# A change to a kernel

A Trainium2 kernel in Tile. Each change is traced through the code before it is run; then its result is given, and at the end why.

## The inputs

The reference program's inputs, by name, type and shape:

~~~text
x: float32 [2, 1024, 256]
ctx_1024: float32 [2, 77, 256]
mask_BxSxS2_ik1: int32 [2, 1024, 77]
L0_attn_Wq: float32 [256, 256]
L0_attn_Wk: float32 [256, 256]
L0_attn_Wv: float32 [256, 256]
L0_attn_rel_table: float32 [511, 16]
L0_attn_gamma: float32 [256]
L0_attn_beta: float32 [256]
L0_xattn_Wq: float32 [16, 256, 16]
L0_xattn_Wk: float32 [16, 256, 16]
L0_xattn_Wv: float32 [16, 256, 16]
L0_xattn_Wu: float32 [256, 256]
L0_xattn_bu: float32 [256]
L0_ffn_W1: float32 [8, 256, 1024]
L0_ffn_b1: float32 [8, 1024]
L0_ffn_W2: float32 [8, 1024, 256]
L0_ffn_b2: float32 [8, 256]
L0_ffn_gate_W: float32 [256, 8]
L0_ffn_shared_W: float32 [256, 256]
L0_ffn_shared_b: float32 [256]
L0_ffn_gamma: float32 [256]
L0_ffn_beta: float32 [256]
~~~

## The kernel

This version passes the check below. Parts that the changes do not touch are left out, as marked.

~~~python
from contextlib import ExitStack
import concourse.bass as bass
import concourse.tile as tile
from concourse import mybir
from concourse.masks import make_identity
from concourse._compat import with_exitstack
F32 = mybir.dt.float32
I32 = mybir.dt.int32
AF = mybir.ActivationFunctionType
ALU = mybir.AluOpType
AX = mybir.AxisListType
P = 128
B = 2
S = 1024
D = 256
H = 16
DH = 16
N = B * S
NT = N // P
QT = S // P
NG = 4
T2 = 77
E = 8
HID = 1024
NH = HID // P
LAG = 10
TS = 256
NTE = (2 * N + E * (TS - 1)) // TS
NS = NTE * TS // P
FLAT = 510
M_TAB = 1016
@with_exitstack
def decoder_kernel(
# ... lines 34 to 36 left out
    context: bass.AP,
    mask: bass.AP,
    a_wq: bass.AP,
    a_wk: bass.AP,
    a_wv: bass.AP,
    a_relT: bass.AP,
    a_gamma: bass.AP,
    a_beta: bass.AP,
    c_wq: bass.AP,
    c_wk: bass.AP,
    c_wv: bass.AP,
    c_wu: bass.AP,
    c_bu: bass.AP,
    f_w1: bass.AP,
# ... lines 51 to 59 left out
):
    nc = tc.nc
    const = ctx.enter_context(tc.tile_pool(name="const", bufs=1))
    small = ctx.enter_context(tc.tile_pool(name="small", bufs=4))
    work = ctx.enter_context(tc.tile_pool(name="work", bufs=2))
    psum = ExitStack()
    ctx.enter_context(psum)
    def banks(name, bufs):
        return psum.enter_context(tc.tile_pool(name=name, bufs=bufs, space=bass.MemoryType.PSUM))
    ps2, ps1 = banks("ps2a", 3), banks("ps1a", 2)
    def big(name):
        return ps2.tile([P, 2, 512], F32, tag="big", name=name)
    def one(name):
        return ps1.tile([P, 512], F32, tag="one", name=name)
    flip = [0]
    def evacuate(dst, src):
        flip[0] ^= 1
        if flip[0]:
            nc.vector.tensor_copy(dst, src)
        else:
            nc.scalar.copy(dst, src)
    dram = ctx.enter_context(tc.tile_pool(name="dram", bufs=1, space=bass.MemoryType.DRAM))
    xnd = dram.tile([N, D], F32, name="xnd")
    pairs = dram.tile([2 * N, D], F32, name="pairs")
    xs = const.tile([P, NT, D], F32, name="xs")
    xf = x.rearrange("b s d -> (b s) d")
    outf = out.rearrange("b s d -> (b s) d")
    for c in range(4):
        nc.sync.dma_start(
            out=xs[:, 4 * c : 4 * c + 4, :],
            in_=xf[512 * c : 512 * c + 512, :].rearrange("(t p) d -> p t d", p=P),
        )
    def load_rows(src, name, cols, pool=const):
        t = pool.tile([P, 2, cols], F32, name=name)
        nc.scalar.dma_start(out=t, in_=src.rearrange("(kc p) f -> p kc f", p=P))
        return t
    def load_bcast(src, name):
        t = const.tile([P, D], F32, name=name)
        nc.gpsimd.dma_start(out=t, in_=src.rearrange("(o d) -> o d", o=1).to_broadcast([P, D]))
        return t
    ident = const.tile([P, P], F32, name="ident")
    make_identity(nc, ident)
    own, extra, use = [], [], []
    i32 = ident.rearrange("p (g r) -> p g r", r=32)
    for i in range(2):
        rows = [const.tile([P, 1], F32, name=f"{n}{i}") for n in ("own", "extra", "use")]
        nc.vector.tensor_reduce(rows[0], i32[:, :, DH * i : DH * i + DH], AX.XY, ALU.add)
        nc.vector.tensor_reduce(rows[1], i32[:, :, DH * (1 - i)], AX.X, ALU.add)
        nc.vector.tensor_tensor(rows[2], rows[0], rows[1], ALU.add)
        for all_, row in zip((own, extra, use), rows):
            all_.append(row)
    nhalf = const.tile([P, NT], F32, name="nhalf")
    nc.gpsimd.memset(nhalf, -0.5)
    def norm_scale(mv, n, eps):
        r = small.tile([P, NT], F32, tag="rstd", name="rstd")
        nc.vector.tensor_scalar(r[:, :n], mv[:, :, 1], eps, None, ALU.add)
        nc.gpsimd.tensor_tensor(r[:, :n], r[:, :n], nhalf[:, :n], ALU.pow)
        return r
    def stats(src, n):
        st = small.tile([P, NT, 6], F32, tag="bnst", name="bnst")
        mv = small.tile([P, NT, 2], F32, tag="bnmv", name="bnmv")
        for t in range(n):
            nc.vector.bn_stats(st[:, t, :], src[:, t, :])
            nc.vector.bn_aggr(mv[:, t, :], st[:, t, :])
        return mv[:, :n, :]
    def normalized(c, live=None):
        src = xs[:, 4 * c : 4 * c + 4, :]
        mv = stats(src, 4)
        r = norm_scale(mv, 4, 1e-5)
        if live is not None:
            nc.vector.tensor_tensor(r[:, :4], r[:, :4], live, ALU.mult)
        xn = work.tile([P, 4, D], F32, tag="xn", name="xn")
        for t in range(4):
            nc.vector.tensor_scalar(
                xn[:, t, :], src[:, t, :], mv[:, t, 0:1], r[:, t : t + 1], ALU.subtract, ALU.mult
            )
        return xn
    def transposed(xn, dst):
        pt = big("pxT")
        for kc in range(2):
            for t in range(4):
                nc.tensor.transpose(
                    pt[:, kc, t * P : (t + 1) * P], xn[:, t, kc * P : (kc + 1) * P], ident
                )
        evacuate(dst, pt)
    def normalized_T(c, dst):
        transposed(normalized(c), dst)
    def add_rows(c, row):
        src = xs[:, 4 * c : 4 * c + 4, :]
        nc.gpsimd.tensor_tensor(src, src, row.unsqueeze(1).to_broadcast([P, 4, D]), ALU.add)
    def affine_residual(o, dst, c, gamma, eps):
        mv = stats(o, 4)
        r = norm_scale(mv, 4, eps)
        for t in range(4):
            nc.vector.scalar_tensor_tensor(
                o[:, t, :], o[:, t, :], mv[:, t, 0:1], gamma, ALU.subtract, ALU.mult
            )
        for t in range(4):
            nc.vector.scalar_tensor_tensor(
                dst[:, t, :], o[:, t, :], r[:, t : t + 1], xs[:, 4 * c + t, :], ALU.mult, ALU.add
            )
    xnT = const.tile([P, 2, N], F32, name="xnT")
    keep = ExitStack()
    kp = keep.enter_context(tc.tile_pool(name="keep", bufs=1))
    bias_o = kp.tile([P, B, QT, D], F32, name="bias_o")
    att = ExitStack()
    at1 = att.enter_context(tc.tile_pool(name="at1", bufs=1))
    at2 = att.enter_context(tc.tile_pool(name="at2", bufs=2))
    first = ExitStack()
    fst = first.enter_context(tc.tile_pool(name="fst", bufs=1))
    wv = load_rows(a_wv, "wv", D, fst)
    wqk = {}
    for name, src in (("wq", a_wq), ("wk", a_wk)):
        raw = load_rows(src, f"{name}raw", D, fst)
        w = at1.tile([P, 2, 2, 4, 2, DH], F32, name=f"{name}2")
        for kc in range(2):
            for G in range(2):
                nc.gpsimd.tensor_copy(
                    w[:, kc, G],
                    raw[:, kc, P * G : P * G + P].rearrange("p (i h d) -> p h i d", i=2, h=4),
                )
        wqk[name] = w.rearrange("p kc g h i d -> p kc (g h i d)")
    gamma_a = load_bcast(a_gamma, "gamma_a")
    beta_a = load_bcast(a_beta, "beta_a")
    def load_heads(src, name, pool):
        t = pool.tile([P, 2, H, DH], F32, name=name)
        for kc in range(2):
            nc.sync.dma_start(
                out=t[:, kc, :, :], in_=src[:, kc * P : (kc + 1) * P, :].rearrange("h p k -> p h k")
            )
        return t.rearrange("p kc h k -> p kc (h k)")
    cx = fst.tile([P, B, D], F32, name="cx")
    for b in range(B):
        nc.sync.dma_start(out=cx[:T2, b, :], in_=context[b])
    mk = fst.tile([P, NT, T2], I32, name="mk")
    nc.sync.dma_start(out=mk, in_=mask.rearrange("b (t p) k -> p (b t) k", p=P))
    cwk = load_heads(c_wk, "cwk", fst)
    cwv = load_heads(c_wv, "cwv", fst)
    cwq = load_heads(c_wq, "cwq", const)
    cwu = const.tile([P, 2, D], F32, name="cwu")
    nc.sync.dma_start(out=cwu, in_=c_wu.rearrange("(kc p) f -> p kc f", p=P))
    bu = load_bcast(c_bu, "bu")
    fgw = load_rows(f_gate, "fgw", E)
    tab = fst.tile([P, M_TAB], F32, name="tab")
    rows = fst.tile([16, FLAT + 8], F32, name="rows")
    nc.scalar.dma_start(out=rows[:, : FLAT + 1], in_=a_relT)
    nc.vector.tensor_copy(
        rows[:, FLAT + 1 :], rows[:, FLAT : FLAT + 1].to_broadcast([16, 7])
    )
    for a in range(8):
        nc.gpsimd.dma_start(
            out=tab[16 * a : 16 * a + 16, : FLAT + 1], in_=rows[:, a : a + FLAT + 1]
        )
    nc.vector.tensor_copy(
        tab[:, FLAT + 1 :], tab[:, FLAT : FLAT + 1].to_broadcast([P, M_TAB - FLAT - 1])
    )
    vaug = at1.tile([P, QT, H, 32, B], F32, name="vaug")
    nc.gpsimd.memset(vaug, 0.0)
    nc.gpsimd.memset(vaug.rearrange("p k h r b -> p (k h) r b")[:, :, DH, :], 1.0)
    shifts = {}
    for i in range(2):
        for qb in range(2):
            m = at1.tile([P, 4, NG, 32], F32, name=f"shift{i}{qb}")
            nc.gpsimd.memset(m, 0.0)
            shifts[i, qb] = m
    for c in range(4):
        normalized_T(c, xnT[:, :, 512 * c : 512 * c + 512])
        add_rows(c, beta_a)
        b, k0 = c // 2, 4 * (c % 2)
        pv = big("pv").rearrange("p a (t f) -> p (a t) f", f=D)
        for t in range(4):
            for kc in range(2):
                nc.tensor.matmul(
                    pv[:, t, :],
                    lhsT=xnT[:, kc, (4 * c + t) * P : (4 * c + t + 1) * P],
                    rhs=wv[:, kc, :],
# ... lines 236 to 238 left out
        evacuate(
            vaug[:, k0 : k0 + 4, :, 0:DH, b],
            pv.rearrange("p t (h d) -> p t h d", h=H),
        )
    pf = one("pflat")
    for kt in range(QT):
        nc.tensor.matmul(
            pf,
            lhsT=tab[:, FLAT : FLAT + P],
            rhs=vaug[:, kt, :, 0:DH, :],
            start=(kt == 0),
            stop=(kt == QT - 1),
        )
    pf = pf.rearrange("p (h d b) -> p h d b", b=B, d=DH)
    for g in range(NG):
        if 960 - 64 * (4 * g + 3) >= FLAT:
            for b in range(B):
                evacuate(
                    bias_o[:, b, :, 64 * g : 64 * g + 64].rearrange(
                        "p t (h d) -> p t h d", h=4
                    ),
                    pf[:, 4 * g : 4 * g + 4, :, b].unsqueeze(1).to_broadcast([P, QT, 4, DH]),
                )
            continue
        pb = big("pb")
        bT = fst.tile([P, S], F32, tag="bT", name="bT", bufs=2)
        bq = bT.rearrange("p (qd qm) -> p qd qm", qm=16)
        for half in range(2):
            flat = 960 - 64 * (4 * g + 3) + 512 * half >= FLAT
            for kt in range(QT):
                for hh in range(4):
                    h = 4 * g + hh
                    m0 = FLAT if flat else 8 * kt + 960 - 64 * h + 512 * half
                    nc.tensor.matmul(
                        pb[32 * hh : 32 * hh + 32, half, : 1 if flat else 512],
                        lhsT=vaug[:, kt, h, 0:DH, :].rearrange("p d b -> p (d b)"),
                        rhs=tab[:, m0 : m0 + (1 if flat else 512)],
                        start=(kt == 0),
                        stop=(kt == QT - 1),
                    )
            src = (
                pb[:, half, 0:1].unsqueeze(2).to_broadcast([P, 64, 8])
                if flat
                else pb[:, half, :].rearrange("p (m r) -> p r m", r=64)[:, ::-1, :]
            )
            evacuate(bq[:, :, 8 * half : 8 * half + 8], src)
        pbt = big("pbt").rearrange("p a (t f) -> p (a t) f", f=P)
        for qt in range(QT):
            nc.tensor.transpose(pbt[:, qt, :], bT[:, qt * P : (qt + 1) * P], ident)
        pbt = pbt.rearrange("p t (h d b) -> p t h d b", h=4, b=B)
        for b in range(B):
            evacuate(
                bias_o[:, b, :, 64 * g : 64 * g + 64].rearrange("p t (h d) -> p t h d", h=4),
                pbt[:, :, :, :, b],
            )
    mb = const.tile([P, NT, T2], F32, name="mb")
    live = const.tile([P, NT], F32, name="live")
    nc.vector.tensor_scalar(mb, mk, 0, -1000000000.0, ALU.is_equal, ALU.mult)
    nc.vector.tensor_reduce(live, mb, AX.X, ALU.max)
    nc.vector.tensor_scalar(live, live, 0.0, None, ALU.is_ge)
    hsel = const.tile([P, 4], F32, name="hsel")
    nc.vector.tensor_reduce(
        hsel, ident.rearrange("p (a j r) -> p j a r", a=2, j=4), AX.XY, ALU.add
    )
    nc.vector.tensor_scalar(hsel, hsel, 0.25, None, ALU.mult)
    cxT = fst.tile([P, 2, B, T2], F32, name="cxT")
    pc = big("pc")
    for kc in range(2):
        for b in range(B):
            nc.tensor.transpose(
                pc[:, kc, b * T2 : (b + 1) * T2],
                cx[:T2, b, kc * P : (kc + 1) * P],
                ident[:T2, :T2],
            )
    evacuate(cxT.rearrange("p kc b t -> p kc (b t)"), pc[:, :, : B * T2])
    kbd = const.tile([P, 2, B, 4, T2], F32, name="kbd")
    for G in range(2):
        pk = one("pk")
        for kc in range(2):
            nc.tensor.matmul(
                pk[:, : B * T2],
                lhsT=cwk[:, kc, P * G : P * G + P],
                rhs=cxT[:, kc, :, :].rearrange("p b t -> p (b t)"),
                start=(kc == 0),
                stop=(kc == 1),
            )
        for j in range(4):
            nc.vector.tensor_scalar(
                kbd[:, G, :, j, :],
                pk[:, : B * T2].rearrange("p (b t) -> p b t", b=B),
                hsel[:, j : j + 1],
                None,
                ALU.mult,
            )
    vx = const.tile([P, B, H, 2, DH], F32, name="vx")
    nc.gpsimd.memset(vx, 0.0)
    for b in range(B):
        pv = one("pcv")
        for kc in range(2):
            nc.tensor.matmul(
                pv[:T2, :D],
                lhsT=cxT[:, kc, b, :],
                rhs=cwv[:, kc, :],
                start=(kc == 0),
                stop=(kc == 1),
            )
        for i in range(2):
            nc.vector.tensor_copy(
                vx[:T2, b, i::2, i, :],
                pv[:T2, :D].rearrange("p (h i d) -> p i h d", i=2, d=DH)[:, i, :, :],
            )
    first.close()
    atp = att.enter_context(tc.tile_pool(name="atp", bufs=12))
    halves = [(b, g, qb) for b in range(B) for g in range(NG) for qb in range(2)]
    units = {}
    outs = {}
    def project(w, name, j):
        b, G = w // 2, w % 2
        cols = slice(512 * j, 512 * j + 512)
        pp = one("pp")
        for kc in range(2):
            nc.tensor.matmul(
                pp,
                lhsT=wqk[name][:, kc, P * G : P * G + P],
                rhs=xnT[:, kc, b * S + 512 * j : b * S + 512 * j + 512],
                start=(kc == 0),
                stop=(kc == 1),
            )
        if name == "wq":
            if j == 0:
                units[w, "q"] = at2.tile([P, S], F32, tag="qc", name=f"qc{w}")
            nc.scalar.copy(units[w, "q"][:, cols], pp)
            return
        for i in range(2):
            if j == 0:
                units[w, "k", i] = at2.tile([P, S], F32, tag=f"kT{i}", name=f"kT{i}_{w}")
            nc.vector.tensor_scalar(
                units[w, "k", i][:, cols], pp, own[i][:, 0:1], extra[i][:, 0:1], ALU.mult, ALU.add
            )
    pieces = [("wk", 0), ("wq", 0), ("wk", 1), ("wq", 1)]
    for piece in pieces:
        project(0, *piece)
    psum.close()
    ring = banks("ring", 8)
    def one(name):
        return ring.tile([P, 512], F32, tag="one", name=name)
    largest = {}
    def stream_a(n, hh):
        h, r = n // 8, n % 8
        b, g, qb = halves[h]
        if h not in largest:
            largest[h] = at2.tile([P, 4, 4, 2], F32, tag="mx", name=f"mx{h}", bufs=3)
        qt, kh = r // 2, r % 2
        s = one("sA")
        r0, q0 = 32 * hh, 512 * qb + P * qt
        nc.tensor.matmul(
            s,
            lhsT=units[h // 4, "q"][r0 : r0 + 32, q0 : q0 + P],
            rhs=units[h // 4, "k", g % 2][r0 : r0 + 32, 512 * kh : 512 * kh + 512],
            start=True,
            stop=True,
        )
        nc.vector.tensor_reduce(
            largest[h][:, qt, hh : hh + 1, kh], s, AX.X, ALU.max
        )
    shifted = {}
    def shift_queries(h):
        b, g, qb = halves[h]
        i = g % 2
        shift = shifts[i, qb]
        nc.vector.tensor_reduce(
            shift[:, :, :, DH * (1 - i)], largest.pop(h), AX.X, ALU.max, negate=True
        )
        qh = at2.tile([P, 512], F32, tag="qB", name=f"qB{h}")
        pm = one("pm")
        for t in range(4):
            nc.tensor.transpose(
                pm[:, P * t : P * t + P], shift[:, t, :, :].rearrange("p h r -> p (h r)"), ident
            )
        nc.vector.scalar_tensor_tensor(
            qh,
            units[h // 4, "q"][:, 512 * qb : 512 * qb + 512],
            use[i][:, 0:1],
            pm,
            ALU.mult,
            ALU.add,
        )
        shifted[h] = qh
    powers = {}
    def stream_b(m, hh):
        h, kt = m // 8, m % 8
        b, g, qb = halves[h]
        r0 = 32 * hh
        s = one("sB")
        nc.tensor.matmul(
            s,
            lhsT=units[h // 4, "k", g % 2][r0 : r0 + 32, kt * P : (kt + 1) * P],
            rhs=shifted[h][r0 : r0 + 32, :],
            start=True,
            stop=True,
        )
        powers[m, hh] = atp.tile([P, 512], F32, tag="pt", name="pt")
        nc.scalar.activation(powers[m, hh], s, AF.Exp, scale=1.0 / 16.0)
    sums = {}
    def times_v(m):
        h, kt = m // 8, m % 8
        b, g, qb = halves[h]
        av = one("av")
        for hh in range(4):
            nc.tensor.matmul(
                av[32 * hh : 32 * hh + 32, :],
                lhsT=vaug[:, kt, 4 * g + hh, :, b],
                rhs=powers.pop((m, hh)),
                start=True,
                stop=True,
            )
        if kt == 0:
            sums[h] = atp.tile([P, 512], F32, tag="avs", name=f"avs{h}", bufs=2)
            nc.scalar.copy(sums[h], av)
            return
        part = atp.tile([P, 512], F32, tag="part", name=f"part{m}", bufs=3)
        nc.scalar.copy(part, av)
        nc.gpsimd.tensor_tensor(sums[h], sums[h], part, ALU.add)
    def collect(h):
        b, g, qb = halves[h]
        if (b, qb) not in outs:
            outs[b, qb] = kp.tile([P, 4, D], F32, tag="o", name=f"o{b}{qb}", bufs=3)
        o, avs = outs[b, qb], sums.pop(h)
        rs = small.tile([P, 4, 4], F32, tag="rs", name="rs")
        po = one("po").rearrange("p (t f) -> p t f", f=P)
        for t in range(4):
            nc.tensor.transpose(po[:, t, :], avs[:, t * P : (t + 1) * P], ident)
        po = po.rearrange("p t (h r) -> p t h r", r=32)
        nc.vector.reciprocal(rs, po[:, :, :, DH])
        nc.vector.tensor_tensor(
            o[:, :, 64 * g : 64 * g + 64].rearrange("p t (h d) -> p t h d", h=4),
            po[:, :, :, 0:DH],
            rs.unsqueeze(3).to_broadcast([P, 4, 4, DH]),
            ALU.mult,
        )
        og = o[:, :, 64 * g : 64 * g + 64]
        nc.gpsimd.tensor_tensor(
            og, og, bias_o[:, b, 4 * qb : 4 * qb + 4, 64 * g : 64 * g + 64], ALU.add
        )
        if g == NG - 1:
            c = 2 * b + qb
            affine_residual(o, xs[:, 4 * c : 4 * c + 4, :], c, gamma_a, 1e-3)
    steps = 8 * len(halves)
    turns = [("a", 0), ("b", 1), ("a", 2), ("b", 3), ("b", 0), ("a", 1), ("b", 2), ("a", 3)]
    with tc.manual_schedule(engines={nc.tensor.engine}):
        for n in range(steps + LAG + 4):
            m = n - LAG
            w, r = n // 32, n % 32
            if w + 1 < 2 * B and r in range(12, 28, 4):
                project(w + 1, *pieces[(r - 12) // 4])
            if n % 8 == 1 and 8 < n < steps + 8:
                shift_queries(n // 8 - 1)
            for stream, hh in turns:
                if stream == "a" and n < steps:
                    stream_a(n, hh)
                if stream == "b" and 0 <= m < steps:
                    stream_b(m, hh)
            if 1 <= m <= steps:
                times_v(m - 1)
            if m % 8 == 3 and 0 < m < steps + 8 and m // 8 >= 1:
                collect(m // 8 - 1)
    att.close()
    psum.close()
    ps2, ps1 = banks("ps2", 3), banks("ps1", 2)
    def one(name):
        return ps1.tile([P, 512], F32, tag="one", name=name)
    logits = const.tile([P, NT, E], F32, name="logits")
    with tc.tile_pool(name="cr2", bufs=2) as cr2:
        qxs, probs, PTs = {}, {}, {}
        def queries(c):
            cols = slice(512 * c, 512 * c + 512)
            transposed(normalized(c, live[:, 4 * c : 4 * c + 4]), xnT[:, :, cols])
            add_rows(c, bu)
            qxs[c] = cr2.tile([P, 2, 512], F32, tag="qx", name=f"qx{c}")
            pq = big("pq")
            for G in range(2):
                for kc in range(2):
                    nc.tensor.matmul(
                        pq[:, G, :],
                        lhsT=cwq[:, kc, P * G : P * G + P],
                        rhs=xnT[:, kc, cols],
                        start=(kc == 0),
                        stop=(kc == 1),
                    )
            nc.scalar.copy(qxs[c], pq)
        def scores(i):
            c, t = i // 4, i % 4
            b = c // 2
            st = cr2.tile([P, H, T2], F32, tag="st", name=f"st{i}", bufs=4)
            off = mb[:, i, :].unsqueeze(1).unsqueeze(1).to_broadcast([P, 2, 4, T2])
            for G in range(2):
                s = big("sC")
                for f in range(2):
                    nc.tensor.matmul(
                        s[:, f, : 4 * T2],
                        lhsT=qxs[c][64 * f : 64 * f + 64, G, P * t : P * t + P],
                        rhs=kbd[64 * f : 64 * f + 64, G, b, :, :].rearrange("p j t -> p (j t)"),
# ... lines 541 to 549 left out
            cm = small.tile([P, H], F32, tag="cm", name="cm")
# ... lines 551 to 555 left out
            cs = small.tile([P, H], F32, tag="cs", name="cs")
# ... lines 557 to 560 left out
        def turn(i):
            c, t = i // 4, i % 4
            if t == 0:
                PTs[c] = cr2.tile([P, H, 512], F32, tag="PT", name=f"PT{c}")
            st = probs.pop(i)
            for G in range(2):
                pp = big("ppT").rearrange("p a (h f) -> p (a h) f", f=P)
                for h in range(8):
                    nc.tensor.transpose(pp[:T2, h, :], st[:, 8 * G + h, :], ident)
                nc.scalar.copy(
                    PTs[c][:T2, 8 * G : 8 * G + 8, P * t : P * t + P], pp[:T2, :, :]
                )
        def attend(c):
            b = c // 2
            PT = PTs.pop(c)
            oT = cr2.tile([P, 2, 512], F32, tag="oT", name=f"oT{c}")
# ... lines 577 to 636 left out
    wmoe = ctx.enter_context(tc.tile_pool(name="wmoe", bufs=3))
    with tc.tile_pool(name="ff1", bufs=1) as ff1, ExitStack() as later:
        srt = ExitStack()
        fs = srt.enter_context(tc.tile_pool(name="fs", bufs=1))
# ... lines 641 to 646 left out
        b2 = ff1.tile([E, D], F32, name="b2")
        nc.scalar.dma_start(out=b2, in_=f_b2)
        b1 = ff1.tile([E * NH, P], F32, name="b1")
        nc.scalar.dma_start(out=b1, in_=f_b1.rearrange("e (hc p) -> (e hc) p", p=P))
        b1T = ff1.tile([P, E * NH], F32, name="b1T")
# ... lines 652 to 654 left out
        rank = ff1.tile([P, E], F32, name="rank")
        for e in range(E):
            nc.gpsimd.memset(rank[:, e : e + 1], float(E - e))
        def counted(name, pattern, base, mult, shape):
            i = ff1.tile(shape, I32, name=f"{name}_i")
            nc.gpsimd.iota(i, pattern=pattern, base=base, channel_multiplier=mult)
            f = ff1.tile(shape, F32, name=name)
            nc.gpsimd.tensor_copy(f, i)
            return f
# ... lines 664 to 667 left out
        ones = ff1.tile([P, P], F32, name="ones")
        nc.gpsimd.memset(ones, 1.0)
        before = ff1.tile([P, P], F32, name="before")
# ... lines 671 to 675 left out
        def gt(name):
            return ff1.tile(shape, F32, name=name)
        def g1(name):
            return ff1.tile([P, NT], F32, name=name)
        def over(v):
            return v.unsqueeze(2).to_broadcast(shape)
# ... lines 682 to 689 left out
        hots = ff1.tile([P, 2, NT, E], F32, name="hots")
        tops = ff1.tile([P, 2, NT], F32, name="tops")
# ... lines 692 to 703 left out
        acca = ff1.tile([P, NT + 9, E], F32, name="acca")
        accb = ff1.tile([P, NT + 9, E], F32, name="accb")
        nc.gpsimd.memset(acca, 0.0)
        nc.gpsimd.memset(accb, 0.0)
        taken = ff1.tile(shape, F32, name="taken")
        nc.vector.tensor_tensor(taken, hots[:, 0], hots[:, 1], ALU.add)
        nc.vector.tensor_copy(acca[:, 9:, :], taken)
        src, dst = acca, accb
# ... lines 712 to 717 left out
        total = ff1.tile([P, E], F32, name="total")
# ... lines 719 to 725 left out
        fill8 = ff1.tile([P, E, E], F32, name="fill8")
# ... lines 727 to 732 left out
        nta = ff1.tile([P, 4 + E], F32, name="nta")
        ntb = ff1.tile([P, 4 + E], F32, name="ntb")
        ntile = ff1.tile([P, E], F32, name="ntile")
# ... lines 736 to 739 left out
        src, dst = nta, ntb
# ... lines 741 to 744 left out
        first = ff1.tile([P, E], F32, name="first")
# ... lines 746 to 749 left out
        sel = ff1.tile([P, 2, NT, E], F32, name="sel")
# ... lines 751 to 753 left out
        slot = ff1.tile([P, 2, NT], F32, name="slot")
        nc.vector.tensor_reduce(slot, sel, AX.X, ALU.add)
        slot_i = ff1.tile([P, 2, NT], I32, name="slot_i")
        part_i = ff1.tile([P, 2, 2, NT], I32, name="part_i")
        part = ff1.tile([P, 2, 2, NT], F32, name="part")
# ... lines 759 to 767 left out
        hi_hot = fs.tile([P, 2 * NT, NS], F32, name="hi_hot")
        given = fs.tile([P, 2 * NT, 2, NS], F32, name="given")
        lo_hot = fs.tile([P, 2 * NT, P], F32, name="lo_hot")
        flat = [P, 2 * NT, NS]
# ... lines 772 to 808 left out
        pair = ff1.tile([P, NS], F32, name="pair")
# ... lines 810 to 815 left out
        to_row = ff1.tile([P, NS], I32, name="to_row")
        from_row = ff1.tile([P, NS], I32, name="from_row")
        nc.vector.tensor_copy(to_row, pair)
        nc.vector.tensor_scalar(from_row, to_row, N - 1, None, ALU.bitwise_and)
        by = ff1.tile([P, NS], F32, name="by")
        nc.vector.tensor_copy(by, pinv[:, NS : 2 * NS])
        past = fs.tile([P, NTE, E], F32, name="past")
# ... lines 823 to 828 left out
        owner = ff1.tile([P, NTE], F32, name="owner")
        nc.vector.tensor_reduce(owner, past, AX.X, ALU.add)
        nc.vector.tensor_scalar(owner, owner, float(E - 1), None, ALU.min)
        owner_i = ff1.tile([P, NTE], I32, name="owner_i")
# ... lines 833 to 839 left out
        b1x = fs.tile([P, NTE, NH, E], F32, name="b1x")
# ... lines 841 to 846 left out
        b1s = ff1.tile([P, NTE, NH], F32, name="b1s")
# ... lines 848 to 853 left out
        acc = ff1.tile([P, NT, D], F32, name="acc")
# ... lines 855 to 871 left out
        def biases(c):
# ... lines 873 to 878 left out
            cT = ff1.tile([E, 4, P], F32, tag="cT", name="cT", bufs=2)
# ... lines 880 to 888 left out
        ff2 = later.enter_context(tc.tile_pool(name="ff2", bufs=2))
        def fetch(i):
            e = nc.sync.value_load(owner_i[0:1, i : i + 1], min_val=0, max_val=E - 1)
            w1 = wmoe.tile([P, 2, HID], F32, tag="w1", name=f"w1_{i}")
# ... lines 893 to 895 left out
            w2 = wmoe.tile([P, NH, D], F32, tag="w2", name=f"w2_{i}")
# ... lines 897 to 899 left out
            xg = ff2.tile([P, 2, D], F32, tag="xg", name=f"xg_{i}", bufs=3)
# ... lines 901 to 910 left out
        def first_layer(i, w1, xg):
# ... lines 912 to 917 left out
            xgT = ff2.tile([P, 2, TS], F32, tag="xgT", name=f"xgT_{i}")
            nc.vector.tensor_copy(xgT, px)
            hT = ff2.tile([P, NH, TS], F32, tag="hT", name=f"hT_{i}")
# ... lines 921 to 936 left out
        def second_layer(i, w2, hT):
            po = one("po2").rearrange("p (s f) -> p s f", s=2)
            y = ff2.tile([P, 2, D], F32, tag="y", name=f"y_{i}")
# ... lines 940 to 972 left out
        for c in range(4):
            a4 = acc[:, 4 * c : 4 * c + 4, :]
            for i in range(2):
                r0 = N * i + 512 * c
                yt = ff2.tile([P, 4, D], F32, tag="yt", name=f"yt_{c}{i}", bufs=4)
# ... lines 978 to 985 left out
_INS = [
# ... lines 987 to 992 left out
def kernel(**inputs):
# ... lines 994 to 1000 left out
    for name in _INS:
# ... lines 1002 to 1006 left out
        args.append(
            nc.dram_tensor(
# ... lines 1009 to 1011 left out
    args.append(nc.dram_tensor("out_0_dram", (B, S, D), F32, kind="ExternalOutput").ap())
# ... lines 1013 to 1017 left out
~~~

## The check

Each version is built for the chip and then run in the instruction-level simulator with its race detector on. The run must end, and the outputs must be finite and agree with the reference within bounds. A version can fail by a data race, a semaphore race, a deadlock, NaN or inf, wrong values, a read of memory that it has not written, or a refusal by the build. The simulator fills memory that was never written with NaN and refuses most reads of bytes that still belong to an earlier tile. Tile gives a tile its slot at its first write; tiles of one tag take their slots in the order in which the code first writes them, while other ready work may be reordered; a deadlock over slots is found when the kernel is built.

## Change 1, to the kernel above

~~~diff
--- before.py
+++ after.py
@@ -66,11 +66,9 @@
     ctx.enter_context(psum)
     def banks(name, bufs):
         return psum.enter_context(tc.tile_pool(name=name, bufs=bufs, space=bass.MemoryType.PSUM))
-    ps2, ps1 = banks("ps2a", 3), banks("ps1a", 2)
-    def big(name):
-        return ps2.tile([P, 2, 512], F32, tag="big", name=name)
+    ring = banks("ring", 8)
     def one(name):
-        return ps1.tile([P, 512], F32, tag="one", name=name)
+        return ring.tile([P, 512], F32, tag="one", name=name)
     flip = [0]
     def evacuate(dst, src):
         flip[0] ^= 1
@@ -84,7 +82,7 @@
     xs = const.tile([P, NT, D], F32, name="xs")
     xf = x.rearrange("b s d -> (b s) d")
     outf = out.rearrange("b s d -> (b s) d")
-    for c in range(4):
+    def load_x(c):
         nc.sync.dma_start(
             out=xs[:, 4 * c : 4 * c + 4, :],
             in_=xf[512 * c : 512 * c + 512, :].rearrange("(t p) d -> p t d", p=P),
@@ -142,8 +140,6 @@
                     pt[:, kc, t * P : (t + 1) * P], xn[:, t, kc * P : (kc + 1) * P], ident
                 )
         evacuate(dst, pt)
-    def normalized_T(c, dst):
-        transposed(normalized(c), dst)
     def add_rows(c, row):
         src = xs[:, 4 * c : 4 * c + 4, :]
         nc.gpsimd.tensor_tensor(src, src, row.unsqueeze(1).to_broadcast([P, 4, D]), ALU.add)
@@ -167,152 +163,175 @@
     at2 = att.enter_context(tc.tile_pool(name="at2", bufs=2))
     first = ExitStack()
     fst = first.enter_context(tc.tile_pool(name="fst", bufs=1))
+    def load_heads(src, name, pool, eng):
+        t = pool.tile([P, 2, H, DH], F32, name=name)
+        for kc in range(2):
+            eng.dma_start(
+                out=t[:, kc, :, :], in_=src[:, kc * P : (kc + 1) * P, :].rearrange("h p k -> p h k")
+            )
+        return t.rearrange("p kc h k -> p kc (h k)")
+    vaug = at1.tile([P, QT, H, 32, B], F32, name="vaug")
+    nc.vector.memset(vaug[:, : QT // 2], 0.0)
+    nc.gpsimd.memset(vaug[:, QT // 2 :], 0.0)
+    load_x(0)
+    raws = {name: load_rows(src, f"{name}raw", D, fst) for name, src in (("wk", a_wk), ("wq", a_wq))}
+    load_x(1)
+    cx = fst.tile([P, B, D], F32, name="cx")
+    for b in range(B):
+        nc.sync.dma_start(out=cx[:T2, b, :], in_=context[b])
+    cwk = load_heads(c_wk, "cwk", fst, nc.scalar)
+    cwv = load_heads(c_wv, "cwv", fst, nc.scalar)
     wv = load_rows(a_wv, "wv", D, fst)
+    load_x(2)
+    load_x(3)
+    mk = fst.tile([P, NT, T2], I32, name="mk")
+    nc.sync.dma_start(out=mk, in_=mask.rearrange("b (t p) k -> p (b t) k", p=P))
+    cwq = load_heads(c_wq, "cwq", const, nc.sync)
+    cwu = const.tile([P, 2, D], F32, name="cwu")
+    nc.sync.dma_start(out=cwu, in_=c_wu.rearrange("(kc p) f -> p kc f", p=P))
     wqk = {}
-    for name, src in (("wq", a_wq), ("wk", a_wk)):
-        raw = load_rows(src, f"{name}raw", D, fst)
+    for name, raw in raws.items():
         w = at1.tile([P, 2, 2, 4, 2, DH], F32, name=f"{name}2")
-        for kc in range(2):
-            for G in range(2):
+        for G in range(2):
+            for kc in range(2):
                 nc.gpsimd.tensor_copy(
                     w[:, kc, G],
                     raw[:, kc, P * G : P * G + P].rearrange("p (i h d) -> p h i d", i=2, h=4),
                 )
         wqk[name] = w.rearrange("p kc g h i d -> p kc (g h i d)")
+    nc.gpsimd.memset(vaug.rearrange("p k h r b -> p (k h) r b")[:, :, DH, :], 1.0)
+    tab = at1.tile([P, M_TAB], F32, name="tab")
+    flat_of = at1.tile([P, 1], F32, name="flat_of")
+    for a in range(8):
+        nc.scalar.dma_start(out=flat_of[16 * a : 16 * a + 16, :], in_=a_relT[:, FLAT : FLAT + 1])
+    nc.vector.tensor_copy(tab[:, FLAT - 7 :], flat_of.to_broadcast([P, M_TAB - FLAT + 7]))
+    for a in range(8):
+        nc.gpsimd.dma_start(
+            out=tab[16 * a : 16 * a + 16, : FLAT + 1 - a], in_=a_relT[:, a : FLAT + 1]
+        )
     gamma_a = load_bcast(a_gamma, "gamma_a")
     beta_a = load_bcast(a_beta, "beta_a")
-    def load_heads(src, name, pool):
-        t = pool.tile([P, 2, H, DH], F32, name=name)
-        for kc in range(2):
-            nc.sync.dma_start(
-                out=t[:, kc, :, :], in_=src[:, kc * P : (kc + 1) * P, :].rearrange("h p k -> p h k")
-            )
-        return t.rearrange("p kc h k -> p kc (h k)")
-    cx = fst.tile([P, B, D], F32, name="cx")
-    for b in range(B):
-        nc.sync.dma_start(out=cx[:T2, b, :], in_=context[b])
-    mk = fst.tile([P, NT, T2], I32, name="mk")
-    nc.sync.dma_start(out=mk, in_=mask.rearrange("b (t p) k -> p (b t) k", p=P))
-    cwk = load_heads(c_wk, "cwk", fst)
-    cwv = load_heads(c_wv, "cwv", fst)
-    cwq = load_heads(c_wq, "cwq", const)
-    cwu = const.tile([P, 2, D], F32, name="cwu")
-    nc.sync.dma_start(out=cwu, in_=c_wu.rearrange("(kc p) f -> p kc f", p=P))
     bu = load_bcast(c_bu, "bu")
     fgw = load_rows(f_gate, "fgw", E)
-    tab = fst.tile([P, M_TAB], F32, name="tab")
-    rows = fst.tile([16, FLAT + 8], F32, name="rows")
-    nc.scalar.dma_start(out=rows[:, : FLAT + 1], in_=a_relT)
-    nc.vector.tensor_copy(
-        rows[:, FLAT + 1 :], rows[:, FLAT : FLAT + 1].to_broadcast([16, 7])
-    )
-    for a in range(8):
-        nc.gpsimd.dma_start(
-            out=tab[16 * a : 16 * a + 16, : FLAT + 1], in_=rows[:, a : a + FLAT + 1]
-        )
-    nc.vector.tensor_copy(
-        tab[:, FLAT + 1 :], tab[:, FLAT : FLAT + 1].to_broadcast([P, M_TAB - FLAT - 1])
-    )
-    vaug = at1.tile([P, QT, H, 32, B], F32, name="vaug")
-    nc.gpsimd.memset(vaug, 0.0)
-    nc.gpsimd.memset(vaug.rearrange("p k h r b -> p (k h) r b")[:, :, DH, :], 1.0)
-    shifts = {}
+    shifts = []
     for i in range(2):
-        for qb in range(2):
-            m = at1.tile([P, 4, NG, 32], F32, name=f"shift{i}{qb}")
-            nc.gpsimd.memset(m, 0.0)
-            shifts[i, qb] = m
-    for c in range(4):
-        normalized_T(c, xnT[:, :, 512 * c : 512 * c + 512])
+        m = at1.tile([P, 4, NG, 32], F32, name=f"shift{i}")
+        nc.vector.memset(m, 0.0)
+        shifts.append(m)
+    def turn_tokens(c):
+        xn = normalized(c)
         add_rows(c, beta_a)
-        b, k0 = c // 2, 4 * (c % 2)
-        pv = big("pv").rearrange("p a (t f) -> p (a t) f", f=D)
-        for t in range(4):
+        for kc in range(2):
+            pt = one("pxT")
+            for t in range(4):
+                nc.tensor.transpose(
+                    pt[:, t * P : (t + 1) * P], xn[:, t, kc * P : (kc + 1) * P], ident
+                )
+            dst = xnT[:, kc, 512 * c : 512 * c + 512]
+            if kc == 0 and c < 2:
+                nc.vector.tensor_copy(dst, pt)
+            else:
+                nc.scalar.copy(dst, pt)
+    def values(c, u):
+        b, k0 = c // 2, 4 * (c % 2) + 2 * u
+        pv = one("pv").rearrange("p (t f) -> p t f", f=D)
+        for t in range(2):
+            tt = 4 * c + 2 * u + t
             for kc in range(2):
                 nc.tensor.matmul(
                     pv[:, t, :],
-                    lhsT=xnT[:, kc, (4 * c + t) * P : (4 * c + t + 1) * P],
+                    lhsT=xnT[:, kc, tt * P : (tt + 1) * P],
                     rhs=wv[:, kc, :],
                     start=(kc == 0),
                     stop=(kc == 1),
                 )
-        evacuate(
-            vaug[:, k0 : k0 + 4, :, 0:DH, b],
-            pv.rearrange("p t (h d) -> p t h d", h=H),
-        )
-    pf = one("pflat")
-    for kt in range(QT):
+        nc.scalar.copy(
+            vaug[:, k0 : k0 + 2, :, 0:DH, b], pv.rearrange("p t (h d) -> p t h d", h=H)
+        )
+    vsum = at1.tile([P, H, DH, B], F32, name="vsum")
+    def add_values():
+        nc.gpsimd.tensor_tensor(vsum, vaug[:, 0, :, 0:DH, :], vaug[:, 1, :, 0:DH, :], ALU.add)
+        for kt in range(2, QT):
+            nc.gpsimd.tensor_tensor(vsum, vsum, vaug[:, kt, :, 0:DH, :], ALU.add)
+    def flat_bias():
+        pf = one("pflat")
         nc.tensor.matmul(
             pf,
             lhsT=tab[:, FLAT : FLAT + P],
-            rhs=vaug[:, kt, :, 0:DH, :],
-            start=(kt == 0),
-            stop=(kt == QT - 1),
-        )
-    pf = pf.rearrange("p (h d b) -> p h d b", b=B, d=DH)
-    for g in range(NG):
-        if 960 - 64 * (4 * g + 3) >= FLAT:
-            for b in range(B):
-                evacuate(
-                    bias_o[:, b, :, 64 * g : 64 * g + 64].rearrange(
-                        "p t (h d) -> p t h d", h=4
-                    ),
-                    pf[:, 4 * g : 4 * g + 4, :, b].unsqueeze(1).to_broadcast([P, QT, 4, DH]),
-                )
-            continue
-        pb = big("pb")
-        bT = fst.tile([P, S], F32, tag="bT", name="bT", bufs=2)
-        bq = bT.rearrange("p (qd qm) -> p qd qm", qm=16)
-        for half in range(2):
-            flat = 960 - 64 * (4 * g + 3) + 512 * half >= FLAT
-            for kt in range(QT):
-                for hh in range(4):
-                    h = 4 * g + hh
-                    m0 = FLAT if flat else 8 * kt + 960 - 64 * h + 512 * half
-                    nc.tensor.matmul(
-                        pb[32 * hh : 32 * hh + 32, half, : 1 if flat else 512],
-                        lhsT=vaug[:, kt, h, 0:DH, :].rearrange("p d b -> p (d b)"),
-                        rhs=tab[:, m0 : m0 + (1 if flat else 512)],
-                        start=(kt == 0),
-                        stop=(kt == QT - 1),
+            rhs=vsum.rearrange("p h d b -> p (h d b)"),
+            start=True,
+            stop=True,
+        )
+        pf = pf.rearrange("p (h d b) -> p h d b", b=B, d=DH)
+        for g in range(NG):
+            if 960 - 64 * (4 * g + 3) >= FLAT:
+                for b in range(B):
+                    nc.scalar.copy(
+                        bias_o[:, b, :, 64 * g : 64 * g + 64].rearrange(
+                            "p t (h d) -> p t h d", h=4
+                        ),
+                        pf[:, 4 * g : 4 * g + 4, :, b].unsqueeze(1).to_broadcast([P, QT, 4, DH]),
                     )
-            src = (
-                pb[:, half, 0:1].unsqueeze(2).to_broadcast([P, 64, 8])
-                if flat
-                else pb[:, half, :].rearrange("p (m r) -> p r m", r=64)[:, ::-1, :]
-            )
-            evacuate(bq[:, :, 8 * half : 8 * half + 8], src)
-        pbt = big("pbt").rearrange("p a (t f) -> p (a t) f", f=P)
-        for qt in range(QT):
-            nc.tensor.transpose(pbt[:, qt, :], bT[:, qt * P : (qt + 1) * P], ident)
+    bTs = {}
+    def bias_half(g, half):
+        if half == 0:
+            bTs[g] = at1.tile([P, S], F32, tag="bT", name=f"bT{g}")
+        bq = bTs[g].rearrange("p (qd qm) -> p qd qm", qm=16)
+        flat = 960 - 64 * (4 * g + 3) + 512 * half >= FLAT
+        pb = one("pb")
+        for kt in range(QT):
+            for hh in range(4):
+                h = 4 * g + hh
+                m0 = FLAT if flat else 8 * kt + 960 - 64 * h + 512 * half
+                nc.tensor.matmul(
+                    pb[32 * hh : 32 * hh + 32, : 1 if flat else 512],
+                    lhsT=vaug[:, kt, h, 0:DH, :].rearrange("p d b -> p (d b)"),
+                    rhs=tab[:, m0 : m0 + (1 if flat else 512)],
+                    start=(kt == 0),
+                    stop=(kt == QT - 1),
+                )
+        src = (
+            pb[:, 0:1].unsqueeze(2).to_broadcast([P, 64, 8])
+            if flat
+            else pb.rearrange("p (m r) -> p r m", r=64)[:, ::-1, :]
+        )
+        nc.scalar.copy(bq[:, :, 8 * half : 8 * half + 8], src)
+    def bias_turn(g, u):
+        pbt = one("pbt").rearrange("p (t f) -> p t f", f=P)
+        for t in range(4):
+            nc.tensor.transpose(
+                pbt[:, t, :], bTs[g][:, (4 * u + t) * P : (4 * u + t + 1) * P], ident
+            )
         pbt = pbt.rearrange("p t (h d b) -> p t h d b", h=4, b=B)
         for b in range(B):
-            evacuate(
-                bias_o[:, b, :, 64 * g : 64 * g + 64].rearrange("p t (h d) -> p t h d", h=4),
+            nc.scalar.copy(
+                bias_o[:, b, 4 * u : 4 * u + 4, 64 * g : 64 * g + 64].rearrange(
+                    "p t (h d) -> p t h d", h=4
+                ),
                 pbt[:, :, :, :, b],
             )
     mb = const.tile([P, NT, T2], F32, name="mb")
     live = const.tile([P, NT], F32, name="live")
-    nc.vector.tensor_scalar(mb, mk, 0, -1000000000.0, ALU.is_equal, ALU.mult)
-    nc.vector.tensor_reduce(live, mb, AX.X, ALU.max)
-    nc.vector.tensor_scalar(live, live, 0.0, None, ALU.is_ge)
     hsel = const.tile([P, 4], F32, name="hsel")
-    nc.vector.tensor_reduce(
-        hsel, ident.rearrange("p (a j r) -> p j a r", a=2, j=4), AX.XY, ALU.add
-    )
-    nc.vector.tensor_scalar(hsel, hsel, 0.25, None, ALU.mult)
     cxT = fst.tile([P, 2, B, T2], F32, name="cxT")
-    pc = big("pc")
-    for kc in range(2):
-        for b in range(B):
-            nc.tensor.transpose(
-                pc[:, kc, b * T2 : (b + 1) * T2],
-                cx[:T2, b, kc * P : (kc + 1) * P],
-                ident[:T2, :T2],
-            )
-    evacuate(cxT.rearrange("p kc b t -> p kc (b t)"), pc[:, :, : B * T2])
     kbd = const.tile([P, 2, B, 4, T2], F32, name="kbd")
-    for G in range(2):
+    vx = const.tile([P, B, H, 2, DH], F32, name="vx")
+    nc.vector.memset(vx, 0.0)
+    def context_turn():
+        nc.vector.tensor_reduce(
+            hsel, ident.rearrange("p (a j r) -> p j a r", a=2, j=4), AX.XY, ALU.add
+        )
+        nc.vector.tensor_scalar(hsel, hsel, 0.25, None, ALU.mult)
+        pc = one("pc").rearrange("p (kc f) -> p kc f", kc=2)
+        for kc in range(2):
+            for b in range(B):
+                nc.tensor.transpose(
+                    pc[:, kc, b * T2 : (b + 1) * T2],
+                    cx[:T2, b, kc * P : (kc + 1) * P],
+                    ident[:T2, :T2],
+                )
+        nc.scalar.copy(cxT.rearrange("p kc b t -> p kc (b t)"), pc[:, :, : B * T2])
+    def context_keys(G):
         pk = one("pk")
         for kc in range(2):
             nc.tensor.matmul(
@@ -323,16 +342,12 @@
                 stop=(kc == 1),
             )
         for j in range(4):
-            nc.vector.tensor_scalar(
+            nc.scalar.mul(
                 kbd[:, G, :, j, :],
                 pk[:, : B * T2].rearrange("p (b t) -> p b t", b=B),
                 hsel[:, j : j + 1],
-                None,
-                ALU.mult,
-            )
-    vx = const.tile([P, B, H, 2, DH], F32, name="vx")
-    nc.gpsimd.memset(vx, 0.0)
-    for b in range(B):
+            )
+    def context_values(b):
         pv = one("pcv")
         for kc in range(2):
             nc.tensor.matmul(
@@ -343,12 +358,14 @@
                 stop=(kc == 1),
             )
         for i in range(2):
-            nc.vector.tensor_copy(
+            nc.scalar.copy(
                 vx[:T2, b, i::2, i, :],
                 pv[:T2, :D].rearrange("p (h i d) -> p i h d", i=2, d=DH)[:, i, :, :],
             )
-    first.close()
-    atp = att.enter_context(tc.tile_pool(name="atp", bufs=12))
+    def mask_bias():
+        nc.vector.tensor_scalar(mb, mk, 0, -1000000000.0, ALU.is_equal, ALU.mult)
+        nc.vector.tensor_reduce(live, mb, AX.X, ALU.max)
+        nc.vector.tensor_scalar(live, live, 0.0, None, ALU.is_ge)
     halves = [(b, g, qb) for b in range(B) for g in range(NG) for qb in range(2)]
     units = {}
     outs = {}
@@ -376,12 +393,6 @@
                 units[w, "k", i][:, cols], pp, own[i][:, 0:1], extra[i][:, 0:1], ALU.mult, ALU.add
             )
     pieces = [("wk", 0), ("wq", 0), ("wk", 1), ("wq", 1)]
-    for piece in pieces:
-        project(0, *piece)
-    psum.close()
-    ring = banks("ring", 8)
-    def one(name):
-        return ring.tile([P, 512], F32, tag="one", name=name)
     largest = {}
     def stream_a(n, hh):
         h, r = n // 8, n % 8
@@ -405,7 +416,7 @@
     def shift_queries(h):
         b, g, qb = halves[h]
         i = g % 2
-        shift = shifts[i, qb]
+        shift = shifts[i]
         nc.vector.tensor_reduce(
             shift[:, :, :, DH * (1 - i)], largest.pop(h), AX.X, ALU.max, negate=True
         )
@@ -462,7 +473,7 @@
     def collect(h):
         b, g, qb = halves[h]
         if (b, qb) not in outs:
-            outs[b, qb] = kp.tile([P, 4, D], F32, tag="o", name=f"o{b}{qb}", bufs=3)
+            outs[b, qb] = kp.tile([P, 4, D], F32, tag="o", name=f"o{b}{qb}", bufs=2)
         o, avs = outs[b, qb], sums.pop(h)
         rs = small.tile([P, 4, 4], F32, tag="rs", name="rs")
         po = one("po").rearrange("p (t f) -> p t f", f=P)
@@ -485,10 +496,43 @@
             affine_residual(o, xs[:, 4 * c : 4 * c + 4, :], c, gamma_a, 1e-3)
     steps = 8 * len(halves)
     turns = [("a", 0), ("b", 1), ("a", 2), ("b", 3), ("b", 0), ("a", 1), ("b", 2), ("a", 3)]
+    between = {
+        0: [lambda: values(0, 0)],
+        1: [lambda: values(0, 1), lambda: turn_tokens(2)],
+        2: [lambda: values(1, 0)],
+        3: [lambda: values(1, 1), lambda: turn_tokens(3)],
+        4: [lambda: values(2, 0)],
+        5: [lambda: values(2, 1)],
+        6: [lambda: values(3, 0)],
+        7: [lambda: values(3, 1), add_values, mask_bias],
+        20: [lambda: bias_half(2, 0)],
+        16: [flat_bias],
+        22: [lambda: bias_half(2, 1)],
+        24: [lambda: bias_turn(2, 0), lambda: bias_turn(2, 1)],
+        26: [lambda: bias_half(3, 0)],
+        28: [lambda: bias_half(3, 1)],
+        30: [lambda: bias_turn(3, 0), lambda: bias_turn(3, 1)],
+    }
     with tc.manual_schedule(engines={nc.tensor.engine}):
+        turn_tokens(0)
+        project(0, "wk", 0)
+        project(0, "wq", 0)
+        turn_tokens(1)
+        project(0, "wk", 1)
+        project(0, "wq", 1)
+        context_turn()
+        for G in range(2):
+            context_keys(G)
+        for b in range(B):
+            context_values(b)
         for n in range(steps + LAG + 4):
             m = n - LAG
             w, r = n // 32, n % 32
+            for job in between.get(n, []):
+                job()
+            if n == 9:
+                first.close()
+                atp = att.enter_context(tc.tile_pool(name="atp", bufs=12))
             if w + 1 < 2 * B and r in range(12, 28, 4):
                 project(w + 1, *pieces[(r - 12) // 4])
             if n % 8 == 1 and 8 < n < steps + 8:
@@ -505,6 +549,8 @@
     att.close()
     psum.close()
     ps2, ps1 = banks("ps2", 3), banks("ps1", 2)
+    def big(name):
+        return ps2.tile([P, 2, 512], F32, tag="big", name=name)
     def one(name):
         return ps1.tile([P, 512], F32, tag="one", name=name)
     logits = const.tile([P, NT, E], F32, name="logits")
~~~

### Trace

1. Hunks in order.
   - Pools `ps2a`/`ps1a` become one `ring` of 8 `[P, 512]` slots, tag "one". `big` is defined only after attention.
   - The `xs` loads become `load_x(c)`; `normalized_T` is removed.
   - Loads are reordered. The `vaug` memset is split over two engines. `tab` moves to `at1` and is filled through `flat_of`. `shifts` drops from four tiles to two.
   - `turn_tokens`, `values`, `add_values`, `flat_bias`, `bias_half`, `bias_turn`, `context_*` and `mask_bias` become functions. Their PSUM tiles are one bank each.
   - `o` goes from 3 to 2 bufs.
   - A `between` table runs the jobs inside the manual TensorE order. `first.close()` and the `atp` opening move to n = 9.

2. PSUM size. A `[P, 512]` F32 tile is 2048 bytes, one bank, so 8 slots fill the 8 banks the Trainium skill gives. `psum.close()` after attention precedes `ps2` (3 × 2 banks) and `ps1` (2 banks), 8 again. `transposed` calls `big`, but its only caller left in the printed lines is `queries`, after `def big`. That closes the name.

3. Does each new tile fit its bank?
   - `pv`: 2 × 256 = 512 columns.
   - `pc`: two pieces of 256, each holding 2 × 77 = 154, and only `: B * T2` is read.
   - `pbt`: 4 × 128 = 512.
   - `pb` uses 512 columns, or column 0 alone when flat, and `pb[:, 0:1]` is then all that is read.

4. Can a start flag spoil a neighbour? The skill says a first matmul clears bits over the bank and the written quadrants. In `values`, t = 0 finishes both kc before t = 1 starts, and t = 0 is not accumulated again. In `bias_half` the four interleaved groups write partitions `32 * hh : 32 * hh + 32`, one quadrant each, so they are independent.

5. Is `tab` the same table? Formerly row 16a + j, column m held `a_relT[j, a + m]`, with the value at 510 past the end. Now `tab[:, FLAT - 7 :]` covers 503..1015 with `flat_of`. The DMA for a writes columns 0..510 − a from source columns a..510, width 511 − a on both sides. For a = 0 it ends at 510; for a = 7 it ends at 503 and 504..1015 stay flat. No column is left unwritten. The overlap at 503 and up is write after write on one tile, which Tile orders. `flat_of` is filled by eight 16-row DMAs, all 128 partitions.

6. Is the flat sum equal? Columns FLAT..FLAT+127 of `tab` are constant over kt, so summing `vaug` over kt first is the same algebra. `vsum` has `[H, DH, B]` order, 512 columns, matching `"p (h d b)"`. `add_values` starts from kt 0 and 1 and adds 2..7. All its operands are SBUF F32, legal for GpSimd.

7. Producers before readers in code order.
   - `project(0, ..., 0)` follows `turn_tokens(0)`, and the j = 1 pieces follow `turn_tokens(1)`.
   - `values(2, 0)` at n = 4 follows `turn_tokens(2)` at n = 1. `values(3, 0)` at n = 6 follows `turn_tokens(3)` at n = 3.
   - `times_v(0)` comes at n = 11, after all values end at n = 7.
   - `flat_bias` at n = 16 precedes `collect(0)` at m = 11, n = 21.
   - Thresholds 768 and 512 make g = 0, 1 flat; 256 and 0 leave g = 2, 3 for `between`. Group 2 is needed at h = 4, m = 43, n = 53, and its turn is at 24. Group 3 is needed at h = 6, n = 69, and its turn is at 30.
   - `project(2, ...)` for batch 1 begins at n = 44.

8. Does `first.close()` at n = 9 cut off a user? `wv` is last read in `values(3, 1)` and `mk` in `mask_bias`, both n = 7. `cx`, `cwk`, `cwv` and `cxT` are used before the loop, and the raws by the early copies. `atp` is bound at n = 9; its first use is `stream_b` at m = 0, n = 10. `tab` and `bT`, used later, sit in `at1`.

9. Slots and deadlock.
   - Every ring tile is first written by TensorE, whose order is code order, and each function drains its own tile without needing a later TensorE instruction.
   - `bT` has one slot: g = 3 at n = 26 follows the last transposes of g = 2 at n = 24.
   - `o` with 2 bufs: `o00` and `o01` end in the affine of h = 6 and 7. `o10` begins with `collect(8)`, later in code.
   - `pt` holds at most 8 of 12.
   - `xn`, 2 slots: chunk 2 waits only for chunk 0's transposes, earlier on TensorE.

10. Two `shifts` tiles instead of four. Each i always writes column `DH * (1 - i)`, so the zeros elsewhere persist from the memset. Half qb = 1 overwrites after qb = 0's transposes have read, a tracked write after read. `add_rows` after `normalized` is the same kind of pair on `xs`.

11. Operand legality. `nc.scalar.mul` takes PSUM and a `[P, 1]` SBUF scale; the skill allows ScalarE a per-partition scale pointer and PSUM reads. The copies out of PSUM are ScalarE or VectorE and F32. The split `vaug` memset is followed by the ones memset and the value copies, in tracked order.

12. Space in the attention phase, bytes per partition.
    - const 55328 (visible tiles)
    - small about 3072
    - work 8192
    - keep 16384 + 8192
    - `at1`: 4096 + 32768 + 4064 + 32 + 4096 + 2048 + 4096 = 51200
    - `at2` 29056
    - `atp` 17 × 2048 = 34816

    The total is 206240 against 212992 usable. Growth over the earlier version is about 2 KiB. The first phase holds 18448 in `fst`, less than `atp`. Constants in left-out lines are unknown, so a small risk stays.

13. `queries`, `scores` and the left-out parts of `attend` and the gate read const tiles still written under the same names: `vx`, `kbd`, `mb`, `live`, `cwu`, `fgw`. `vx` keeps its zeros on the unwritten halves through `nc.vector.memset(vx, 0.0)`.

14. Weighing: no step ended in a fault. The riskiest new access is the reuse of `fst` space by `atp`, closed by `if n == 9: first.close()` coming after `7: [lambda: values(3, 1), add_values, mask_bias]`. The remaining doubt is space or a builder refusal. The forecast is a pass.

Verdict before the run: it passes the check (chance of passing: 81 in 100).

### Result

The version passed the check.

## Why change 1 passed

A near version read memory that it had not written, or went out of bounds:

~~~text
RuntimeError: Attempt to read data for sbuf tensor bias_o_95 (id: 16) accessed memory that's uninitialized
~~~

From that version to this one:

~~~diff
--- before.py
+++ after.py
@@ -507,5 +507,6 @@
         7: [lambda: values(3, 1), add_values, mask_bias],
         20: [lambda: bias_half(2, 0)],
-        22: [lambda: bias_half(2, 1), flat_bias],
+        16: [flat_bias],
+        22: [lambda: bias_half(2, 1)],
         24: [lambda: bias_turn(2, 0), lambda: bias_turn(2, 1)],
         26: [lambda: bias_half(3, 0)],
~~~

The likeliest place to break was the order of `flat_bias` against `collect`. `collect(h)` adds `bias_o[:, b, 4 * qb : 4 * qb + 4, 64 * g : 64 * g + 64]`. It runs when `m % 8 == 3` and `m // 8 >= 1`, so `collect(0)` comes at m = 11, n = 21. It reads group 0, which only `flat_bias` writes, since 768 ≥ 510 (group 1: 512 ≥ 510).

Here `16: [flat_bias]` traces that write five trips earlier. Tile takes its dependencies from the order in which the code makes its accesses, so the GpSimd add waits for the ScalarE copy.

In the near version `flat_bias` stood in the list of key 22, one trip after `collect(0)`. The read was then traced with no earlier writer, and a write traced later can only be ordered after it. The message names `bias_o_95` as uninitialized. It does not name the reader; `collect(0)` is likely.

Groups 2 and 3 hold too: their turns at n = 24 and 30 precede `collect(4)` at n = 53 and `collect(6)` at n = 69. The rule comes from the code's trace order; the message confirms that this read of memory not yet written is refused.

On a chip. No chip run of this version is shown, and a pass in the simulator leaves that open.

The trace in hindsight. The forecast was right. Step 7 decided it: "`flat_bias` at n = 16 precedes `collect(0)` at m = 11, n = 21", the very order the near version breaks. The space total of 206240 bytes recounts, as do the 18448 bytes of `fst` before padding.

Step 14 ranked the `fst`/`atp` reuse as riskiest, but the near version failed at the pair closed in step 7. Step 12 left constants in unseen lines open. Step 13 rested partly on left-out lines for the readers of `vx`, `cwu` and `fgw`, and step 2's "only caller left" could not be tested there. The result settles these for this build and its simulated run: space sufficed and no name was missing.

To carry over. When setup work is moved into a hand-scheduled loop, compute the trip at which each buffer's first reader is traced and check that its writer's trip, including place within the trip, comes earlier.
